# A change to a kernel

A Trainium2 kernel in Tile for eight cores. Each change is traced through the code before it is run; then its result is given, and at the end why.

## The inputs

From the reference program:

~~~python
kernel_name = 'mk_sandwich_d2_jaxref_r8_121982'
~~~

The reference program's inputs, by name, type and shape, before any split over the cores:

~~~text
L0_attn_X: bfloat16 [2, 1024, 128]
L0_attn_W_qkv: bfloat16 [128, 3072]
L0_attn_W_out: bfloat16 [1024, 128]
L0_ffn_norm_weight: bfloat16 [128]
L0_ffn_router_w: bfloat16 [8, 128]
L0_ffn_sw1: bfloat16 [128, 512]
L0_ffn_sb1: bfloat16 [512]
L0_ffn_sw2: bfloat16 [512, 128]
L0_ffn_sb2: bfloat16 [128]
L0_ffn_ew1: bfloat16 [8, 128, 512]
L0_ffn_eb1: bfloat16 [8, 512]
L0_ffn_ew2: bfloat16 [8, 512, 128]
L0_ffn_eb2: bfloat16 [8, 128]
L1_attn_Wq: bfloat16 [2048, 128]
L1_attn_Wk: bfloat16 [2048, 128]
L1_attn_Wv: bfloat16 [2048, 128]
L1_attn_Wo: bfloat16 [128, 2048]
L1_attn_lambda_q1: bfloat16 [8, 128]
L1_attn_lambda_k1: bfloat16 [8, 128]
L1_attn_lambda_q2: bfloat16 [8, 128]
L1_attn_lambda_k2: bfloat16 [8, 128]
L1_attn_rms_scale: bfloat16 [256]
L1_ffn_w1_w: bfloat16 [512, 128]
L1_ffn_w1_s: bfloat16 [512]
L1_ffn_w2_w: bfloat16 [512, 128]
L1_ffn_w2_s: bfloat16 [512]
L1_ffn_h1_w: bfloat16 [512, 512]
L1_ffn_h1_s: bfloat16 [512]
L1_ffn_h2_w: bfloat16 [512, 512]
L1_ffn_h2_s: bfloat16 [512]
L1_ffn_w3_w: bfloat16 [128, 512]
L1_ffn_w3_s: bfloat16 [128]
~~~

## The kernel

This version passes the check below. Parts that the changes do not touch are left out, as marked.

~~~python
import math
import concourse.bass as bass
from concourse import mybir
from concourse.masks import make_identity
AF = mybir.ActivationFunctionType
ALU = mybir.AluOpType
AX = mybir.AxisListType.X
ENG = mybir.EngineType
BF, F16, F32, I32, U32 = (
    mybir.dt.bfloat16,
    mybir.dt.float16,
    mybir.dt.float32,
    mybir.dt.int32,
    mybir.dt.uint32,
# ... lines 15 to 32 left out
    return spec
class Clock:
    def __init__(self):
# ... lines 36 to 51 stand in the diff
            return 500.0 if n <= 64 else 150 + 1.1 * n
        n = max([n] + [i.free_size() for i in ins if not i.dtype == BF])
        return 70 + (1.05 if wide else 0.55) * n + 60 * sum(1 for i in ins if i.free_size() == 1)
    def see(self, e, name, a, kw):
        aps = [v for v in a if isinstance(v, bass.AP)]
        out = kw.get("out")
        if out is None:
# ... lines 59 to 61 left out
        ins = aps + [v for k, v in kw.items() if isinstance(v, bass.AP) and k not in ("out", "accum_out")]
        outs = [out] + ([kw["accum_out"]] if kw.get("accum_out") is not None else [])
# ... lines 64 to 78 left out
        self.mark = max(self.mark, end + lat)
# ... lines 80 to 87 left out
            return r
        return call
class Stream:
# ... lines 91 to 96 stand in the diff
    V, S, G, T = Engine(ck, "D", nc.vector), Engine(ck, "A", nc.scalar), Engine(ck, "G", nc.gpsimd), Engine(ck, "P", nc.tensor)
    out = outs[0]
    with (
        tc.tile_pool(name="cst", bufs=1) as cst,
        tc.tile_pool(name="ps", bufs=1, space=bass.MemoryType.PSUM) as ps,
    ):
        cur = {}
        bank = {}
        def free_at(tag):
            n = bank.get(tag, [None])[0]
            return max(ck.w.get(n, 0.0), ck.r.get(n, 0.0))
        def ptile(tag, shape, dt=F32):
            n = 2 if tag == "S" else 1
            t = ps.tile(shape, dt, name="ps" + tag, tag=tag, bufs=n)
            q = bank.setdefault(tag, [])
            if len(q) == n:
                ck.r[t[:].name] = free_at(tag)
                q.pop(0)
            q.append(t[:].name)
            return t
        def wk(shape, dt, name, **kw):
            return cur["wk"].tile(shape, dt, name=name, **kw)
# ... lines 119 to 131 left out
        G.memset(rows[:], 0.0)
# ... lines 133 to 179 left out
        id32 = cst.tile([128, 128], F32, name="id32")
        make_identity(nc, id32[:])
        ones32 = cst.tile([128, 128], F32, name="ones32")
# ... lines 183 to 187 left out
        mhalf = cst.tile([128, 8], F32, name="mhalf")
        G.memset(mhalf[:], -0.5)
        onesb = cst.tile([128, 1], BF, name="onesb")
# ... lines 191 to 195 left out
        for r in range(2):
            G.memset(cbt[r][:, 8:9], 1.0)
        idb = cst.tile([128, 128], BF, name="idb")
        idh = cst.tile([128, 128], F16, name="idh")
        V.tensor_copy(idb[:], id32[:])
        V.tensor_copy(idh[:], id32[:])
        ident = {F32: id32, BF: idb, F16: idh}
# ... lines 203 to 214 left out
        held = {}
        side_tags = ["A", "B"]
        timed = [False]
        slots = [False]
        def now():
            return ck.t["P"]
        def acq(*tags):
            while True:
                free = [t for t in tags if not held.get(t) and (not timed[0] or free_at(t) <= now() + 150)]
                if free:
                    t = min(free, key=free_at)
                    held[t] = True
                    return t
                yield POLL
        def rel(t):
            held[t] = False
        def run(g):
            while True:
                try:
                    next(g)
                except StopIteration as e:
                    return e.value
        side = []
        def add(gen, prio, low=False):
            side.append(Stream(gen, prio, low))
            side.sort(key=lambda x: x.prio)
        def pump(lo=-1, hi=99):
            for x in list(side):
                if not lo <= x.prio <= hi or x.gate > now() + 50 or ck.t["D"] > now() + (500 if x.low else 2500):
                    continue
                ck.mark = 0.0
                print("STEP %d %s"%(now(), x.gen.gi_code.co_name))
                try:
                    y = next(x.gen)
                except StopIteration:
                    side.remove(x)
# ... lines 251 to 259 stand in the diff
                return True
            return False
        def wait_for(cond):
            n = 0
            while not cond():
                if not pump():
                    ck.t["P"] += 50
                    n += 1
                    assert n < 20000, [(x.gen.gi_code.co_name, x.gate, now()) for x in side]
        def fill(end, slack, urgent=900):
            first = True
            while first or now() + 300 < end + slack:
                if pump():
                    first = False
                elif now() + 50 < end:
                    ck.t["P"] += 50
                else:
                    break
            while now() + 300 < end + urgent and pump(0, 1.5):
                pass
        def evac(dst, src):
            if timed[0] and not slots[0] and ck.t["A"] < ck.t["D"] + 100:
                S.copy(dst, src)
            else:
                V.tensor_copy(dst, src)
        def exchange(dst, src, pattern, kind):
            with tc.collective(replica_groups=GROUPS, shared_outs=[dst[:]], sems=1) as cc:
                (recv,) = cc.sems
                inc = cc.remote_dma_broadcast_einops(dst[:], src, remote_sem=recv, **{kind: pattern})
                cc.wait_inc(recv, inc, acquire=[dst[:]])
            ck.t["G"] = max(ck.t["G"], ck.w.get(src.name, 0.0)) + 300
            ck.w[dst[:].name] = ck.t["G"] + 3300
        def network(safe):
            D0 = F32 if safe else F16
            D1 = F32 if safe else BF
            sfx = "s" if safe else "f"
            NW = 514 if safe else 520
            def guard():
                sq = wk([128, 384], BF, "sq", bufs=1)
                acc = wk([128, 2], F32, "sqacc")
                S.activation(sq[:], W[:], AF.Square, accum_out=acc[:, 0:1])
                S.activation(sq[:, 0:128], Wo0[:], AF.Square, accum_out=acc[:, 1:2])
                pg = ptile("E", [128, 2, 128])
                for i in range(2):
                    T.matmul(pg[:, i, :], lhsT=W[:, i:384:3], rhs=W[:, i:384:3], start=True, stop=True)
                yield
                gr = wk([128, 2, 128], BF, "gr", bufs=1)
                V.tensor_tensor(out=gr[:], in0=pg[:], in1=bd[:].unsqueeze(1).to_broadcast([128, 2, 128]), op=ALU.mult)
                pf = ptile("B", [128, 2])
                T.matmul(pf[:], lhsT=ones32[:], rhs=acc[:], start=True, stop=True)
                pm = ptile("O", [128, 2, 128])
                T.matmul(pm[:, 0, :], lhsT=gr[:, 0, :], rhs=gr[:, 1, :], start=True, stop=True)
                T.matmul(pm[:, 1, :], lhsT=gr[:, 1, :], rhs=gr[:, 0, :], start=True, stop=True)
# ... lines 313 to 324 left out
                pt = ptile("B", [128, 2])
# ... lines 326 to 351 left out
            xc = [st([128, 128], F32, "xc", tag="xc%d" % b) for b in range(2)]
            mu = [st([128, 2], F32, "mu", tag="mu%d" % b) for b in range(2)]
# ... lines 354 to 360 left out
            def norm0(b, half, fast):
                sl = slice(4 * half, 4 * half + 4)
                cs = range(4 * half, 4 * half + 4)
                s6 = wk([128, 4, 6], F32, "s6")
                rs = wk([128, 4], F32, "rs0", bufs=2)
                ve = wk([128, 4], F32, "ve0")
# ... lines 367 to 386 left out
            def flip0(b, half, h, tag, eng):
                pt = ptile(tag, [128, 4, 128], D0)
# ... lines 389 to 448 left out
            def safe_probs(score, scale):
# ... lines 450 to 455 left out
                V.tensor_scalar(out=nm[:], in0=m[:], scalar1=-scale, scalar2=0.0, op0=ALU.mult, op1=ALU.add)
# ... lines 457 to 459 left out
                for n in range(2):
                    pt = ptile("A", [128, 4, 128])
                    for c in range(4):
                        T.transpose(pt[:, c, :], e[:, 4 * n + c, :], id32[:])
                    V.tensor_copy(pT[:, 4 * n : 4 * n + 4, :], pt[:])
                return pT
            snd, rcv = [None, None], [None, None]
            def send_tile(b):
                snd[b] = st([128, 8, 128], D0, "snd", tag="snds" if safe else "snd%d" % b)
            def normalize(Os):
                On = wk([128, 4, 128], D0, "On", tag="On" + sfx)
# ... lines 471 to 473 left out
                for j in range(2):
                    V.tensor_tensor(out=On[:, :, 64 * j : 64 * j + 64], in0=Os[j][:, :, 0:64], in1=rl[:, j, :].unsqueeze(2).to_broadcast([128, 4, 64]), op=ALU.mult)
                return On
            def post0(b, qh, On):
                t = yield from acq(*side_tags)
                pt = ptile(t, [128, 4, 128], D0)
                for g in range(4):
                    T.transpose(pt[:, g, :], On[:, g, :], ident[D0][:])
                OT = wk([128, 4, 128], D0, "OT", tag="OT" + sfx)
                V.tensor_copy(OT[:], pt[:])
                rel(t)
                yield
                t = yield from acq(*side_tags)
                po = ptile(t, [128, 4, 128])
                for g in range(4):
                    T.matmul(po[:, g, :], lhsT=OT[:, g, :], rhs=Wod[:], start=True, stop=True)
                if qh == 0:
                    send_tile(b)
                V.tensor_copy(snd[b][:, 4 * qh : 4 * qh + 4, :], po[:])
                rel(t)
                if qh == 1:
                    rcv[b] = st([128, 8, 128], D0, "rcv", tag="rcvs" if safe else "rcv%d" % b)
                    exchange(rcv[b], snd[b][:], "R p S f -> S p R f", "rearrange")
            def l0_safe(b):
                for qh in range(2):
                    Os = [ptile("OE"[j], [128, 4, 65]) for j in range(2)]
                    for j in range(2):
                        hs = slice(64 * j, 64 * j + 64)
                        for g in range(4):
                            pT = safe_probs(lambda s, n: T.matmul(s[:, n, :], lhsT=QT[b][hs, 4 * qh + g, :], rhs=KT[b][hs, 4 * n : 4 * n + 4, :], start=True, stop=True), SC0)
                            for c in range(8):
# ... lines 505 to 548 stand in the diff
            for b in range(2):
                src1[b] = st([128, 258], D1, "src1", tag="src1%d" % b)
# ... lines 551 to 566 stand in the diff
                V.tensor_scalar(out=nT[:], in0=pn[:], scalar1=vec[:, 36:37], scalar2=0.0, op0=ALU.mult, op1=ALU.add)
                rel(t)
# ... lines 569 to 575 stand in the diff
                    T.matmul(pl[:], lhsT=nT[:], rhs=vec[:, 37:45], start=True, stop=True)
                    z = wk([128, 8], F32, "z", tag="z%d" % b, bufs=1)
                    V.tensor_scalar(out=z[:], in0=pl[:], scalar1=-1.0, scalar2=80.0, op0=ALU.mult, op1=ALU.min)
                    rel(t)
# ... lines 580 to 589 left out
                    V.max_index(out=ix[:], in_max=mx[:], in_values=pr[:])
                    sm = wk([128, 1], F32, "sm", tag="sm%d" % b, bufs=1)
                    V.tensor_scalar(out=sm[:], in0=mx[:, 0:1], scalar1=mx[:, 1:2], scalar2=1e-6, op0=ALU.add, op1=ALU.add)
# ... lines 593 to 612 stand in the diff
                    yield from router()
                te = yield from acq(*reversed(side_tags))
# ... lines 615 to 621 stand in the diff
                    for c in range(4):
                        T.matmul(ph[:, c, :], lhsT=ew1[:, e, c * 128 : (c + 1) * 128], rhs=nTb[:], start=True, stop=e not in PE_BIAS)
                        if e in PE_BIAS:
                            T.matmul(ph[:, c, :], lhsT=rows[0:36, :], rhs=idb[0:36, 4 * e + c : 4 * e + c + 1].to_broadcast([36, 128]), start=False, stop=True)
                    hb = wk([128, 4, 128], BF, "hb", tag="hb%d" % (0 if not timed[0] else b), bufs=4)
                    if e in PE_BIAS and timed[0] and (not slots[0] or ck.t["A"] < ck.t["D"] - 1500):
                        S.activation(hb[:], ph[:], AF.Relu)
                    elif e in PE_BIAS:
                        V.tensor_scalar(out=hb[:], in0=ph[:], scalar1=0.0, scalar2=0.0, op0=ALU.max, op1=ALU.add)
                    else:
                        V.tensor_tensor(out=hb[:], in0=ph[:], in1=nb1[:, 4 * e : 4 * e + 4].unsqueeze(2).to_broadcast([128, 4, 128]), op=ALU.max)
                    hbs[e] = hb
                    rel(t)
                def w2(e):
                    for c in range(4):
                        T.matmul(eo[:, e % 4, :], lhsT=hbs[e][:, c, :], rhs=ew2[:, e, c, :], start=(c == 0), stop=(c == 3 and e < 8))
                    if e == 8:
                        T.matmul(eo[:, 0, :], lhsT=cT[:], rhs=cbias[:], start=False, stop=True)
                def fold(e):
                    na = wk([128, 128], F32, "facc", tag="facc%d" % b, bufs=3)
                    if e == 0:
                        V.tensor_scalar(out=na[:], in0=eo[:, 0, :], scalar1=cb[:, 0:1], scalar2=0.0, op0=ALU.mult, op1=ALU.add)
                    else:
                        V.scalar_tensor_tensor(out=na[:], in0=eo[:, e % 4, :], scalar=cb[:, e : e + 1], in1=acc[0][:], op0=ALU.mult, op1=ALU.add)
                    acc[0] = na
                done = [0]
                def folds(n):
# ... lines 649 to 687 stand in the diff
                for mq in range(4):
                    t = yield from acq(*side_tags)
                    pq = ptile(t, [128, 4, 128])
                    for i in range(4):
                        m = 4 * mq + i
                        T.matmul(pq[:, i, :], lhsT=com["t"][:, m // 2, (m % 2) * 128 : (m % 2) * 128 + 128], rhs=src1[b][:, 130:258], start=True, stop=True)
                    qt = st([128, 4, 128], D1, "q1", tag="q1%d%s" % (mq, "s" if safe else "%d" % b))
                    evac(qt[:], pq[:])
                    Q1[b][mq] = qt
                    rel(t)
# ... lines 698 to 703 left out
            def l1_exp(i, s):
                b, o, c = i // 16, i // 8 % 2, i % 8
                pt = cur["pp"].tile([128, 8, 128], BF, name="P", tag="P", bufs=20)
# ... lines 707 to 713 stand in the diff
                    tu = yield from (acq("O", "E") if slots[0] or safe else acq("O", "E", "A", "B"))
                    U = ptile(tu, [128, 2, 129])
                    for i in range(2):
                        if safe:
                            qm = Q1[b][h // 2][:, (2 * h + i) % 4, :]
                            pT = safe_probs(lambda s, n: [T.matmul(s[:, n, 128 * k : 128 * k + 128], lhsT=qm, rhs=ag[b][:, 4 * n + k, 130:258], start=True, stop=True) for k in range(4)], SC1)
                        for c in range(8):
# ... lines 721 to 782 stand in the diff
                yield
                ta = yield from acq(*side_tags)
# ... lines 785 to 791 left out
                V.scalar_tensor_tensor(out=gg[:], in0=th[:], scalar=1.0, in1=pa[:], op0=ALU.add, op1=ALU.mult)
                rel(ta)
                t = yield from acq(*side_tags)
# ... lines 795 to 798 left out
                hb = wk([128, 4, 128], BF, "hb1", tag="hb1%d" % b, bufs=1)
                V.scalar_tensor_tensor(out=hb[:], in0=gg[:], scalar=0.5, in1=pc[:], op0=ALU.mult, op1=ALU.mult)
                rel(t)
                return hb
            def ffn1_b(b, hb):
                for wT in (h1T, h2T):
                    t = yield from acq(*side_tags)
                    pa = ptile(t, [128, 4, 128])
                    for oc in range(4):
                        for ic in range(4):
                            T.matmul(pa[:, oc, :], lhsT=wT[:, ic, oc * 128 : (oc + 1) * 128], rhs=hb[:, ic, :], start=(ic == 0), stop=(ic == 3))
                    hb = wk([128, 4, 128], BF, "hb2", tag="hb2%d" % b)
                    S.activation(hb[:], pa[:], AF.Gelu)
                    rel(t)
                    yield
                t = yield from acq(*side_tags)
# ... lines 815 to 825 stand in the diff
                cs = st([128, NW], D1, "cs")
                if safe:
# ... lines 828 to 836 left out
                t = yield from acq(*side_tags)
                pw = ptile(t, [128, 2, 128], D1)
                for e in range(2):
                    T.transpose(pw[:, e, :], wo[:, e * 128 : (e + 1) * 128], ident[D1][:])
                rsc = wk([128, 2], F32, "rsc")
                V.tensor_scalar(out=rsc[:], in0=vec[:, 62:64], scalar1=1.0 - LAMBDA_INIT, scalar2=0.0, op0=ALU.mult, op1=ALU.add)
                woT = wk([128, 2, 128], D1, "woT", tag="woT" + sfx, bufs=1)
                V.tensor_tensor(out=woT[:], in0=pw[:], in1=rsc[:].unsqueeze(2).to_broadcast([128, 2, 128]), op=ALU.mult)
                rel(t)
                yield
                t = yield from acq(*side_tags)
# ... lines 848 to 856 left out
                V.tensor_tensor(out=ll[:], in0=vec[:, 64:68:2], in1=vec[:, 65:68:2], op=ALU.mult)
                if safe:
                    V.tensor_copy(cs[:, 0:256], pa[:, 0:2, :].rearrange("p a b -> p (a b)"))
                    G.memset(cs[:, 513:514], 0.0)
# ... lines 861 to 863 left out
                rel(t)
                yield
                t = yield from acq(*side_tags)
                pl = ptile(t, [128, 2])
                T.matmul(pl[:], lhsT=ones32[:], rhs=ll[:], start=True, stop=True)
                le = wk([128, 2], F32, "le")
                V.tensor_scalar(out=le[:], in0=pl[:], scalar1=38.0, scalar2=0.0, op0=ALU.min, op1=ALU.add)
                rel(t)
# ... lines 872 to 875 left out
                tail = cs[:, 512:514] if safe else cs[:, 512:516].bitcast(F32)
                V.tensor_scalar(out=tail[:, 0:1], in0=ex[:, 0:1], scalar1=ex[:, 1:2], scalar2=LAMBDA_INIT, op0=ALU.subtract, op1=ALU.add)
                if not safe:
                    t = yield from acq(*side_tags)
                    pn = ptile(t, [128, 2, 128])
# ... lines 881 to 899 left out
                    pt = ptile(t, [128, 2])
# ... lines 901 to 914 left out
                tails = com["t"][:, :, 512:514] if safe else com["t"][:, :, 512:516].bitcast(F32)
                V.tensor_copy(lam[:], tails[:, :, 0])
                com["lam"] = lam
                if not safe:
                    oks = wk([128, 8], F32, "oks")
                    V.tensor_copy(oks[:], tails[:, :, 1])
# ... lines 921 to 923 left out
                    t = yield from acq(*side_tags)
                    pt = ptile(t, [128, 2])
                    T.matmul(pt[0:1, 0:1], lhsT=om[:], rhs=ones32[:, 0:1], start=True, stop=True)
                    V.tensor_scalar(out=fi[:], in0=pt[0:1, 0:1], scalar1=127.5, scalar2=0.0, op0=ALU.is_lt, op1=ALU.add)
                    rel(t)
            def prep_vec():
                t = yield from acq(*side_tags)
                pv = ptile(t, [128, 128], BF)
                T.transpose(pv[:], rows[:], idb[:])
                V.tensor_copy(vec[:], pv[:, 0:68])
                V.tensor_copy(vecb[:], pv[:, 0:36])
                V.tensor_scalar(out=nb1[:], in0=vec[:, 0:36], scalar1=-1.0, scalar2=0.0, op0=ALU.mult, op1=ALU.add)
                rel(t)
                yield
            def prep_ffn0():
                z = wk([128, 36, 9], BF, "zb", bufs=1)
                G.memset(z[:], 0.0)
                es = [e for e in range(9) if e not in PE_BIAS]
                for e in es:
                    G.tensor_copy(z[:, 4 * e : 4 * e + 4, e], vecb[:, 4 * e : 4 * e + 4])
                yield ew2
                t = yield from acq(*side_tags)
                pb = ptile(t, [128, 128])
                for e in es:
                    for c in range(4):
                        T.matmul(pb[0:9, :], lhsT=z[:, 4 * e + c, :], rhs=ew2[:, e, c, :], start=(e == es[0] and c == 0), stop=(e == es[-1] and c == 3))
                V.tensor_tensor(out=cbias[:], in0=pb[0:9, :], in1=b2[:], op=ALU.add)
                rel(t)
                cbdone["done"] = True
                return
                yield
            def prep_ffn1():
                dg = cur["st"].tile([128, 17, 128], BF, name="dg")
                for k in range(0, 17, 4):
                    yield
                    n = min(4, 17 - k)
                    V.tensor_tensor(out=dg[:, k : k + n, :], in0=idb[:].unsqueeze(1).to_broadcast([128, n, 128]), in1=vec[:, 45 + k : 45 + k + n].unsqueeze(2).to_broadcast([128, n, 128]), op=ALU.mult)
                yield w3n
                jobs = []
                for n, k0, dst in ((w1n, 0, w1T), (w2n, 4, w2T)):
                    jobs.append(([n[:, c, :] for c in range(4)], [k0 + c for c in range(4)], dst[:].rearrange("p (a b) -> p a b", a=4)))
                for n, k0, dst in ((h1n, 8, h1T), (h2n, 12, h2T)):
                    for oc in range(4):
                        jobs.append(([n[:, oc, 128 * c : 128 * c + 128] for c in range(4)], [k0 + oc] * 4, dst[:, :, oc * 128 : (oc + 1) * 128]))
                jobs.append(([w3n[:, 128 * c : 128 * c + 128] for c in range(4)], [16] * 4, w3T[:]))
                for blocks, ks, dst in jobs:
                    t = yield from acq(*side_tags)
                    pt = ptile(t, [128, 4, 128])
                    for c in range(4):
# ... lines 973 to 979 stand in the diff
                for b in range(2):
                    run(head_late(b)) if b else (head(b), proj(b, 0, 1, QT[b], gam[:], "A", "v"), own(b))
                    l0_safe(b)
                    if b == 0:
                        run(prep_l1())
                    run(ffn0(b))
# ... lines 986 to 992 stand in the diff
            timed[0] = True
            for t, at in ((x[0], 2.6), (W, 2.8), (Wo0, 2.9), (x[1], 3.5), (rows, 10), (wq1, 17), (wk1, 17.5), (wv1, 18), (wo1, 18.5), (ew2, 24), (b2, 25), (ew1, 27), (w1n, 28), (w2n, 28), (h1n, 28), (h2n, 28), (w3n, 28.5)):
                ck.w[t[:].name] = at * 1000.0
            def prep():
                yield rows
                yield from prep_vec()
                add(prep_ffn1(), 9, True)
                add(prep_l1(), 3.5)
            def tail_q0():
                t = yield from acq(*side_tags)
                proj(0, 0, 1, QT[0], gam[:], t, "v")
                rel(t)
                yield
# ... lines 1006 to 1016 left out
            def l0_values(i):
# ... lines 1018 to 1023 left out
                ck.t["P"] += 109
                if c == 7:
                    return normalize(Os[0])
            def post(i, On):
                b, qh = i // 16, i // 8 % 2
                yield On
                yield from post0(b, qh, On)
# ... lines 1031 to 1056 stand in the diff
                head(0)
                add(tail_q0(), 2)
# ... lines 1059 to 1064 stand in the diff
                        vnext = 0
                    pt = cur["pp"].tile([128, 2, 512], BF, name="P", tag="P", bufs=20)
                    S.activation(pt[:], ss.pop(i)[:], AF.Exp, scale=SC0)
                    print("EST0", i, ck.t["A"]-900)
                    P[0][i] = pt
                    end = ck.t["A"]
                    while vnext < i and (vnext % 8 or vnext == 0 or vnext < i - 1):
                        On = l0_values(vnext)
                        if On is not None:
                            add(post(vnext, On), 0)
                        vnext += 1
                    if i == 5:
                        own(0)
# ... lines 1078 to 1089 stand in the diff
                wait_for(lambda: ag[0] is not None and com.get("lam") is not None)
                qd = [False, False]
                def queries(b):
                    yield from l1_q(b)
                    yield ag[b]
                    qd[b] = True
# ... lines 1096 to 1101 stand in the diff
                add(both(1), 4)
                for i in range(32):
                    b, o, c = i // 16, i // 8 % 2, i % 8
# ... lines 1105 to 1107 left out
                    print("EST1", i, ck.t["A"]-900)
                    end = ck.t["A"]
                    if c == 7:
                        add(values(b, o), 0)
                    if not asked and ag[1] is not None:
                        asked = True
                        add(queries(1), 1)
                    if i == 14:
                        while not qd[1]:
                            if not asked and ag[1] is not None:
                                asked = True
                                add(queries(1), 1)
                            wait_for(lambda: qd[1] or (not asked and ag[1] is not None))
                    pump(0, 0)
                    pump(0.5, 3.5)
                    pump(0.5, 3.5)
                    fill(end, 200, 0)
                    if i + 2 < 32:
# ... lines 1126 to 1134 stand in the diff
            tc.tile_pool(name="fpp", bufs=1) as cur["pp"],
        ):
            network(False)
        held.clear()
        v = nc.values_load(fi[0:1, 0:1], min_val=0, max_val=1)
        with tc.If(v != 0):
            with (
                tc.tile_pool(name="sst", bufs=1) as cur["st"],
                tc.tile_pool(name="swk", bufs=1) as cur["wk"],
            ):
                network(True)
~~~

## The check

Each version is built for the chip and then run in the instruction-level simulator with its race detector on. The run must end, and the outputs must be finite and agree with the reference within bounds. A version can fail by a data race, a semaphore race, a deadlock, NaN or inf, wrong values, a read of memory that it has not written, or a refusal by the build. The simulator fills memory that was never written with NaN and refuses most reads of bytes that still belong to an earlier tile. Tile gives a tile its slot at its first write; tiles of one tag take their slots in the order in which the code first writes them, while other ready work may be reordered; a deadlock over slots is found when the kernel is built.

## Change 1, to the kernel above

~~~diff
--- before.py
+++ after.py
@@ -36,16 +36,17 @@
         self.t = {"P": 0.0, "A": 0.0, "D": 0.0, "G": 0.0}
         self.w, self.r, self.by = {}, {}, {}
         self.mark = 0.0
+        self.rate = 1.95
     def cost(self, e, name, out, ins, kw):
         n = out.free_size()
         wide = out.dtype == F32 or any(str(i.space).endswith("PSUM") for i in ins)
         if e == "P":
             l = kw.get("lhsT", ins[0])
             if l.dtype == F32:
-                return 2.1 * n + 60
+                return 4.1 * n / self.rate + 60
             if l.shape[0] == 64:
                 return 186.0
-            return n / 1.95 + (11 if n == 65 else 2)
+            return n / self.rate + (11 if n == 65 else 2)
         if e == "A":
             return 60 + 0.83 * n
         if e == "G":
@@ -91,6 +92,7 @@
     def __init__(self, gen, prio, low=False):
         self.gen, self.prio, self.low, self.gate = gen, prio, low, 0.0
 POLL = "poll"
+GO = "go"
 def kernel(tc, ins, outs):
     nc = tc.nc
     ck = Clock()
@@ -251,9 +253,9 @@
                     return True
                 if y is None:
                     x.gate = ck.mark
-                elif y is POLL:
+                elif y is POLL or y is GO:
                     x.gate = 0.0
-                    if ck.mark == 0.0:
+                    if ck.mark == 0.0 and y is POLL:
                         continue
                 else:
                     x.gate = ck.w.get(y[:].name, 0.0)
@@ -505,44 +507,50 @@
                                 T.matmul(Os[j][:, g, :], lhsT=pT[:, c, :], rhs=Va[b][:, c, j, :], start=(c == 0), stop=(c == 7))
                     run(post0(b, qh, normalize(Os)))
             var = [None, None]
-            def advance(b, o, eps, dt, name):
-                s6 = wk([128, 6], F32, "as6", tag="as6%d" % b)
+            def advance(b, o, eps, dt, name, into=None):
+                def small(n, w=1):
+                    return wk([128, w], F32, n, tag="%s%d" % (n, b))
+                s6 = small("as6", 6)
                 V.bn_stats(s6[:], o)
+                mv = small("amv", 2)
+                V.bn_aggr(mv[:], s6[:])
+                ve = small("ave")
+                V.tensor_scalar(out=ve[:], in0=mv[:, 1:2], scalar1=1e-5, scalar2=0.0, op0=ALU.add, op1=ALU.add)
+                r = small("ar")
+                G.tensor_tensor(out=r[:], in0=ve[:], in1=mhalf[:, 0:1], op=ALU.pow)
+                last = eps is None
+                if last:
+                    d = wk([128, 128], F32, "ad", tag="ad%d" % b)
+                    V.tensor_scalar(out=d[:], in0=o, scalar1=mv[:, 0:1], scalar2=0.0, op0=ALU.subtract, op1=ALU.add)
+                    xm = wk([128, 128], F32, "axm", tag="axm%d" % b)
+                    V.tensor_scalar(out=xm[:], in0=xc[b][:], scalar1=mu[b][:, 0:1], scalar2=0.0, op0=ALU.add, op1=ALU.add)
+                    x4 = wk([128, 128], BF, name, tag="%s%d" % (name, b))
+                    V.scalar_tensor_tensor(out=x4[:], in0=d[:], scalar=r[:], in1=xm[:], op0=ALU.mult, op1=ALU.add)
+                    return x4
                 junk = wk([128, 128], F32, "junk", bufs=1)
-                cov = wk([128, 1], F32, "cov", tag="cov%d" % b)
+                cov = small("cov")
                 V.scalar_tensor_tensor(out=junk[:], in0=o, scalar=2.0 / 128.0, in1=xc[b][:], op0=ALU.mult, op1=ALU.mult, accum_out=cov[:])
-                mv = wk([128, 2], F32, "amv", tag="amv%d" % b)
-                V.bn_aggr(mv[:], s6[:])
-                ve = wk([128, 1], F32, "ave", tag="ave%d" % b)
-                V.tensor_scalar(out=ve[:], in0=mv[:, 1:2], scalar1=1e-5, scalar2=0.0, op0=ALU.add, op1=ALU.add)
-                r = wk([128, 1], F32, "ar", tag="ar%d" % b)
-                G.tensor_tensor(out=r[:], in0=ve[:], in1=mhalf[:, 0:1], op=ALU.pow)
-                yield
                 pv = mu[b][:, 1:2] if var[b] is None else var[b][:]
-                vpe = wk([128, 1], F32, "vpe", tag="vpe%d" % b)
-                V.tensor_scalar(out=vpe[:], in0=pv, scalar1=eps or 0.0, scalar2=0.0, op0=ALU.add, op1=ALU.add)
-                q = wk([128, 1], F32, "aq", tag="aq%d" % b)
+                vpe = small("vpe")
+                V.tensor_scalar(out=vpe[:], in0=pv, scalar1=eps, scalar2=0.0, op0=ALU.add, op1=ALU.add)
+                q = small("aq")
                 V.tensor_scalar(out=q[:], in0=mv[:, 1:2], scalar1=r[:], scalar2=cov[:], op0=ALU.mult, op1=ALU.add)
-                s = wk([128, 1], F32, "as", tag="as%d" % b)
-                if eps is not None:
-                    v2 = wk([128, 1], F32, "av2", tag="av2%d" % b)
-                    V.tensor_scalar(out=v2[:], in0=q[:], scalar1=r[:], scalar2=vpe[:], op0=ALU.mult, op1=ALU.add)
-                    G.tensor_tensor(out=s[:], in0=v2[:], in1=mhalf[:, 0:1], op=ALU.pow)
+                s = small("as")
+                v2 = small("av2")
+                V.tensor_scalar(out=v2[:], in0=q[:], scalar1=r[:], scalar2=vpe[:], op0=ALU.mult, op1=ALU.add)
+                G.tensor_tensor(out=s[:], in0=v2[:], in1=mhalf[:, 0:1], op=ALU.pow)
                 t = wk([128, 128], F32, "at", tag="at%d" % b)
                 V.tensor_scalar(out=t[:], in0=o, scalar1=mv[:, 0:1], scalar2=r[:], op0=ALU.subtract, op1=ALU.mult)
-                if eps is None:
-                    x4 = wk([128, 128], BF, name)
-                    V.scalar_tensor_tensor(out=x4[:], in0=t[:], scalar=mu[b][:, 0:1], in1=xc[b][:], op0=ALU.add, op1=ALU.add)
-                    return x4
                 xn = wk([128, 128], F32, "xn%d" % b, tag="xn%d" % b, bufs=2)
                 V.tensor_tensor(out=xn[:], in0=t[:], in1=xc[b][:], op=ALU.add)
                 xc[b] = xn
-                vn = wk([128, 1], F32, "vn%d" % b, tag="vn%d" % b, bufs=2)
+                vn = small("vn")
                 V.tensor_scalar(out=vn[:], in0=q[:], scalar1=r[:], scalar2=pv, op0=ALU.mult, op1=ALU.add)
                 var[b] = vn
-                yield
-                h = wk([128, 128], dt, name, tag=name + sfx)
-                V.tensor_scalar(out=h[:], in0=xn[:], scalar1=s[:], scalar2=0.0, op0=ALU.mult, op1=ALU.add)
+                h = into
+                if h is None:
+                    h = wk([128, 128], dt, name, tag=name + sfx)[:]
+                V.tensor_scalar(out=h, in0=xn[:], scalar1=s[:], scalar2=0.0, op0=ALU.mult, op1=ALU.add)
                 return h
             ag = [None, None]
             src1 = [None, None]
@@ -551,16 +559,18 @@
                 G.memset(src1[b][:, 128:130], 1.0)
             def ffn0(b):
                 yield rcv[b]
+                while b and timed[0] and not free1[0]:
+                    yield POLL
                 t = yield from acq(*side_tags)
                 pf = ptile(t, [128, 128])
                 for k in range(8):
                     T.matmul(pf[:], lhsT=ident[D0][:], rhs=rcv[b][:, k, :], start=(k == 0), stop=(k == 7))
-                n = yield from advance(b, pf[:], 1e-13, F32, "n0")
+                n = advance(b, pf[:], 1e-13, F32, "n0")
                 rel(t)
                 yield
                 t = yield from acq(*side_tags)
                 pn = ptile(t, [128, 128])
-                T.transpose(pn[:], n[:], id32[:])
+                T.transpose(pn[:], n, id32[:])
                 nTb = wk([128, 128], BF, "nTb", tag="nTb%d" % b, bufs=1)
                 V.tensor_scalar(out=nTb[:], in0=pn[:], scalar1=vec[:, 36:37], scalar2=0.0, op0=ALU.mult, op1=ALU.add)
                 nT = wk([128, 128], F32, "nT", tag="nT%d" % b, bufs=1)
@@ -569,7 +579,7 @@
                 yield
                 cb = cbt[b]
                 cT = wk([9, 128], F32, "cT", tag="cT%d" % b, bufs=1)
-                routed = [False]
+                routed, turned = [False], [False]
                 def router():
                     t = yield from acq(*side_tags)
                     pl = ptile(t, [128, 8])
@@ -593,20 +603,20 @@
                     ixf = wk([128, 2], F32, "ixf", tag="ixf%d" % b, bufs=1)
                     V.tensor_copy(ixf[:], ix[:, 0:2])
                     V.reciprocal(sm[:], sm[:])
-                    yield
                     ws = wk([128, 2], F32, "ws", tag="ws%d" % b, bufs=1)
                     V.tensor_scalar(out=ws[:], in0=mx[:, 0:2], scalar1=sm[:], scalar2=0.0, op0=ALU.mult, op1=ALU.add)
                     c2 = wk([128, 8], F32, "c2", tag="c2%d" % b, bufs=1)
                     V.tensor_scalar(out=c2[:], in0=iota[:], scalar1=ixf[:, 1:2], scalar2=ws[:, 1:2], op0=ALU.is_equal, op1=ALU.mult)
                     V.tensor_scalar(out=cb[:, 0:8], in0=iota[:], scalar1=ixf[:, 0:1], scalar2=ws[:, 0:1], op0=ALU.is_equal, op1=ALU.mult)
                     V.tensor_tensor(out=cb[:, 0:8], in0=cb[:, 0:8], in1=c2[:], op=ALU.add)
+                    routed[0] = True
                     yield
                     t = yield from acq(*side_tags)
                     pc = ptile(t, [128, 128])
                     T.transpose(pc[0:9, :], cb[:], id32[:])
                     V.tensor_copy(cT[:], pc[0:9, :])
                     rel(t)
-                    routed[0] = True
+                    turned[0] = True
                 if timed[0]:
                     add(router(), 0.9 + b)
                 else:
@@ -615,7 +625,7 @@
                 eo = ptile(te, [128, 4, 128])
                 hbs, acc = {}, [None]
                 def ready_cb():
-                    return routed[0] and (not timed[0] or "done" in cbdone)
+                    return turned[0] and (not timed[0] or "done" in cbdone)
                 def w1(e):
                     t = yield from acq(*side_tags)
                     ph = ptile(t, [128, 4, 128])
@@ -649,39 +659,41 @@
                     while routed[0] and done[0] < n:
                         fold(done[0])
                         done[0] += 1
+                def out(e):
+                    while done[0] <= e - 4:
+                        folds(e - 3)
+                        if done[0] <= e - 4:
+                            yield POLL
+                    yield hbs[e]
+                    if e == 8:
+                        while not ready_cb():
+                            yield POLL
+                    w2(e)
+                    folds(e)
                 for e in range(9):
-                    if e >= 4:
-                        while done[0] <= e - 5:
-                            folds(e - 4)
-                            if done[0] <= e - 5:
-                                yield POLL
                     yield from w1(e)
-                    if e >= 1:
-                        if e >= 2:
-                            yield hbs[e - 1]
-                        w2(e - 1)
-                    folds(e - 1)
-                yield hbs[8]
-                while done[0] < 5 or not ready_cb():
-                    folds(8)
-                    yield POLL
-                w2(8)
-                folds(8)
+                    if e >= 2:
+                        yield from out(e - 2)
+                    else:
+                        yield GO
+                for e in (7, 8):
+                    yield from out(e)
                 yield
                 folds(9)
                 rel(te)
-                h = yield from advance(b, acc[0][:], 1e-5, D1, "h2")
-                G.tensor_copy(src1[b][:, 0:128], h[:])
+                h = advance(b, acc[0][:], 1e-5, D1, "h2", src1[b][:, 0:128])
                 yield
                 t = yield from acq(*side_tags)
                 pt = ptile(t, [128, 128], D1)
-                T.transpose(pt[:], h[:], ident[D1][:])
+                T.transpose(pt[:], h, ident[D1][:])
                 V.tensor_copy(src1[b][:, 130:258], pt[:])
                 rel(t)
                 ag[b] = st([128, 8, 258], D1, "ag", tag="ags" if safe else "ag%d" % b)
                 exchange(ag[b], src1[b][:], "R p f -> S p R f", "repeat")
+                free1[0] = True
             Q1 = [[None] * 4, [None] * 4]
             cbdone = {}
+            free1 = [False]
             P = [{}, {}]
             com = {}
             def l1_q(b):
@@ -707,7 +719,7 @@
                 S.activation(pt[:].rearrange("p a b -> p (a b)"), s[:].rearrange("p a b -> p (a b)"), AF.Exp, scale=SC1)
                 P[b][o, c] = pt
             oacc = [None, None]
-            def l1_values(b, o):
+            def l1_values(b, o, done=None):
                 Un = wk([128, 4, 128], D1, "Un", tag="Un" + sfx)
                 for hh in range(4):
                     h = 4 * o + hh
@@ -721,62 +733,55 @@
                             l = pT[:, c, :] if safe else P[b][o, c][:, 2 * hh + i, :]
                             T.matmul(U[:, i, :], lhsT=l, rhs=ag[b][:, c, 0:129], start=(c == 0), stop=(c == 7))
                         if i == 0:
-                            yield
+                            yield GO
                     rl = wk([128, 2], F32, "rl1")
                     V.reciprocal(rl[:], U[:, :, 128])
                     u2 = wk([128, 128], F32, "u2")
                     V.tensor_scalar(out=u2[:], in0=U[:, 1, 0:128], scalar1=rl[:, 1:2], scalar2=com["lam"][:, h : h + 1], op0=ALU.mult, op1=ALU.mult)
                     V.scalar_tensor_tensor(out=Un[:, hh, :], in0=U[:, 0, 0:128], scalar=rl[:, 0:1], in1=u2[:], op0=ALU.mult, op1=ALU.subtract)
                     rel(tu)
-                    yield
+                    if hh % 2 and done is not None:
+                        done(Un, hh // 2)
+                    if hh < 3:
+                        yield GO
                 return Un
-            def l1_project(b, o, Un):
+            def l1_project(b, o, Un, p):
                 cm = com["t"]
                 t = yield from acq(*side_tags)
-                pt = ptile(t, [128, 4, 128], D1)
-                for hh in range(4):
-                    T.transpose(pt[:, hh, :], Un[:, hh, :], ident[D1][:])
-                UT = wk([128, 4, 128], D1, "UT", tag="UT" + sfx)
+                pt = ptile(t, [128, 2, 128], D1)
+                for k in range(2):
+                    T.transpose(pt[:, k, :], Un[:, 2 * p + k, :], ident[D1][:])
+                UT = wk([128, 2, 128], D1, "UT", tag="UT" + sfx)
                 V.tensor_copy(UT[:], pt[:])
                 rel(t)
                 yield
                 t = yield from acq(*side_tags)
-                pg = ptile(t, [128, 4, 128])
-                for hh in range(4):
-                    T.matmul(pg[:, hh, :], lhsT=cm[:, 4 * o + hh, 256:384], rhs=UT[:, hh, :], start=True, stop=True)
-                TU = wk([128, 4, 128], D1, "TU", tag="TU" + sfx)
-                V.tensor_tensor(out=TU[:], in0=pg[:], in1=UT[:], op=ALU.mult)
-                rel(t)
-                yield
-                t = yield from acq(*side_tags)
-                pm = ptile(t, [128, 4])
-                one = ones32[:, 0:1] if safe else onesb[:]
-                for hh in range(4):
-                    T.matmul(pm[:, hh : hh + 1], lhsT=TU[:, hh, :], rhs=one, start=True, stop=True)
-                ms = wk([128, 4], F32, "ms")
-                V.tensor_scalar(out=ms[:], in0=pm[:], scalar1=1.0 / 256.0, scalar2=1e-5, op0=ALU.mult, op1=ALU.add)
-                rel(t)
-                rr = wk([128, 4], F32, "rr")
-                G.tensor_tensor(out=rr[:], in0=ms[:], in1=mhalf[:, 0:4], op=ALU.pow)
-                t = yield from acq(*side_tags)
-                pb = ptile(t, [128, 4, 128])
-                for hh in range(4):
-                    T.matmul(pb[:, hh, :], lhsT=UT[:, hh, :], rhs=cm[:, 4 * o + hh, 384:512], start=True, stop=True)
-                yield
-                for hh in range(4):
+                pg = ptile(t, [128, 2, 256])
+                for k in range(2):
+                    T.matmul(pg[:, k, :], lhsT=UT[:, k, :], rhs=cm[:, 4 * o + 2 * p + k, 256:512], start=True, stop=True)
+                ms = wk([128, 2], F32, "ms")
+                tu = wk([128, 128], F32, "junk2", bufs=1)
+                for k in range(2):
+                    V.scalar_tensor_tensor(out=tu[:], in0=pg[:, k, 0:128], scalar=1.0 / 256.0, in1=Un[:, 2 * p + k, :], op0=ALU.mult, op1=ALU.mult, accum_out=ms[:, k : k + 1])
+                me = wk([128, 2], F32, "me")
+                V.tensor_scalar(out=me[:], in0=ms[:], scalar1=1e-5, scalar2=0.0, op0=ALU.add, op1=ALU.add)
+                rr = wk([128, 2], F32, "rr")
+                G.tensor_tensor(out=rr[:], in0=me[:], in1=mhalf[:, 0:2], op=ALU.pow)
+                yield
+                for k in range(2):
                     na = wk([128, 128], F32, "oacc%d" % b, tag="oacc%d" % b, bufs=2)
                     if oacc[b] is None:
-                        V.tensor_scalar(out=na[:], in0=pb[:, hh, :], scalar1=rr[:, hh : hh + 1], scalar2=0.0, op0=ALU.mult, op1=ALU.add)
+                        V.tensor_scalar(out=na[:], in0=pg[:, k, 128:256], scalar1=rr[:, k : k + 1], scalar2=0.0, op0=ALU.mult, op1=ALU.add)
                     else:
-                        V.scalar_tensor_tensor(out=na[:], in0=pb[:, hh, :], scalar=rr[:, hh : hh + 1], in1=oacc[b][:], op0=ALU.mult, op1=ALU.add)
+                        V.scalar_tensor_tensor(out=na[:], in0=pg[:, k, 128:256], scalar=rr[:, k : k + 1], in1=oacc[b][:], op0=ALU.mult, op1=ALU.add)
                     oacc[b] = na
                 rel(t)
             def ffn1_a(b):
-                h3 = yield from advance(b, oacc[b][:], 1e-5, BF, "h3")
+                h3 = advance(b, oacc[b][:], 1e-5, BF, "h3")
                 yield
                 t = yield from acq(*side_tags)
                 pt = ptile(t, [128, 128], BF)
-                T.transpose(pt[:], h3[:], idb[:])
+                T.transpose(pt[:], h3, idb[:])
                 h3T = wk([128, 128], BF, "h3T")
                 V.tensor_copy(h3T[:], pt[:])
                 rel(t)
@@ -815,11 +820,11 @@
                 po = ptile(t, [128, 128])
                 for ic in range(4):
                     T.matmul(po[:], lhsT=hb[:, ic, :], rhs=w3T[:, ic, :], start=(ic == 0), stop=(ic == 3))
-                x4 = yield from advance(b, po[:], None, BF, "x4")
+                x4 = advance(b, po[:], None, BF, "x4")
                 rel(t)
                 return x4
             def finish(b, x4):
-                fin = wk([128, 8, 128], BF, "fin", bufs=1)
+                fin = wk([128, 8, 128], BF, "fin", tag="fin%d" % (0 if safe else b), bufs=1)
                 exchange(fin, x4[:], "R p f -> S p R f", "repeat")
                 nc.sync.dma_start(out=out[b].rearrange("(r p) f -> p r f", p=128), in_=fin[:])
             def prep_l1():
@@ -973,7 +978,7 @@
                         T.matmul(pt[:, c, :], lhsT=blocks[c], rhs=dg[:, ks[c], :], start=True, stop=True)
                     evac(dst, pt[:])
                     rel(t)
-                    yield
+                    yield GO
             if safe:
                 timed[0] = False
                 side_tags[:] = ["A", "B", "E", "O"]
@@ -986,7 +991,8 @@
                     run(l1_q(b))
                     for o in range(2):
                         Un = run(l1_values(b, o))
-                        run(l1_project(b, o, Un))
+                        for p in range(2):
+                            run(l1_project(b, o, Un, p))
                     x4 = run(ffn1_b(b, run(ffn1_a(b))))
                     finish(b, x4)
                 return
@@ -1031,26 +1037,25 @@
                 if qh == 1:
                     add(ffn0(b), 1 + b)
             oct_done = [0]
-            left = [2, 2]
+            left = [4, 4]
             blocks = [0]
             tails = [0]
-            def project(b, o, Un):
+            def project(b, o, Un, p):
                 yield Un
-                yield from l1_project(b, o, Un)
+                yield from l1_project(b, o, Un, p)
                 left[b] -= 1
             def values(b, o):
-                Un = yield from l1_values(b, o)
+                yield from l1_values(b, o, lambda Un, p: add(project(b, o, Un, p), 1))
                 oct_done[0] += 1
-                add(project(b, o, Un), 1)
             def both(b):
                 while left[b]:
                     yield POLL
+                while b and not exps_done[0]:
+                    yield POLL
                 hb = yield from ffn1_a(b)
-                tails[0] += 1
-                while tails[0] < 2 or not exps_done[0]:
+                while not exps_done[0]:
                     yield POLL
-                print("ESTT", b, now())
-                fins[b] = yield from ffn1_b(b, hb)
+                finish(b, (yield from ffn1_b(b, hb)))
             fins = [None, None]
             exps_done = [False]
             with tc.manual_schedule(engines={ENG.PE, ENG.Activation, ENG.DVE}):
@@ -1059,6 +1064,7 @@
                 add(prep(), 3)
                 own0 = [False]
                 slots[0] = True
+                ck.rate = 1.95
                 ss = {0: l0_scores(0), 1: l0_scores(1)}
                 for i in range(32):
                     if i == 0:
@@ -1078,12 +1084,14 @@
                     if i == 14:
                         wait_for(lambda: ready1[0])
                     if i == 16:
-                        add(prep_ffn0(), 4)
+                        add(prep_ffn0(), 8)
                     fill(end, 500)
                     if i + 2 < 32:
                         ss[i + 2] = l0_scores(i + 2)
+                    pump(0, 1.5)
                 On = l0_values(31)
                 slots[0] = False
+                ck.rate = 1.3
                 add(post(31, On), 0)
                 side_tags[:] = ["A", "O", "E", "B"]
                 P[0].clear()
@@ -1096,6 +1104,7 @@
                 add(queries(0), 0)
                 wait_for(lambda: qd[0])
                 slots[0] = True
+                ck.rate = 1.95
                 ss = {0: l1_scores(0), 1: l1_scores(1)}
                 asked = False
                 add(both(0), 4)
@@ -1126,9 +1135,8 @@
                         ss[i + 2] = l1_scores(i + 2)
                 exps_done[0] = True
                 slots[0] = False
+                ck.rate = 1.3
                 wait_for(lambda: not side)
-                for b in range(2):
-                    finish(b, fins[b])
         with (
             tc.tile_pool(name="fst", bufs=1) as cur["st"],
             tc.tile_pool(name="fwk", bufs=2) as cur["wk"],
~~~

### Trace

1. The hunks, in order.
- Clock: `self.rate`, used only in cost estimates.
- `GO`: a yield that polls without the `ck.mark` test.
- `advance`: a plain function now, with `small()` for [128,1] to [128,6] tiles, a `last` branch, and `into=`.
- `ffn0`: waits on `free1`, uses the AP `n`, splits `routed` from `turned`, moves W2 two experts behind W1 through `out(e)`, and has h2 written into `src1[b][:, 0:128]`.
- `l1_values`: a `done` callback per head pair.
- `l1_project`: works per pair; `pg` is [128,2,256], and `junk2`, `ms`, `me`, `rr` are small.
- `ffn1_a`, `ffn1_b`, `finish`: `x4` and `fin` get a tag per b.
- `prep_ffn1`: yields `GO`.
- Drivers: `left=[4,4]`, `finish` moves inside `both`, new rates and priorities.

2. `rate`, `GO` and priorities. They change the order in which Python emits instructions. `run()` ignores the yielded value, so the safe network is unaffected by `GO`. `4.1/1.95 = 2.10`, so the old fp32 estimate is kept at the default rate. This closes.

3. PSUM size of `pg`. [128,2,256] F32 is 512 x 4 = 2048 bytes, one bank. Each matmul writes 256 columns, at 0 or 256, with `start=True, stop=True`. The second `start` clears bits of the bank and not data, as the Trainium skill's PSUM page states, and neither half accumulates. The reads by `V.scalar_tensor_tensor(out=tu[:], in0=pg[:, k, 0:128], ... in1=Un[:, 2 * p + k, :]` take one PSUM input and one SBUF input, which is legal on VectorE.

4. Value of `ms`. Before: TU = (G^T-type product of UT) * UT, summed over partitions by a matmul with ones, divided by 256. Now: pg[:, k, 0:128] = UT.T @ cm[..., 256:384], which is Un times the matrix, multiplied by Un and summed along the free axis. If M is that matrix, the old sum is Un·(M^T Un) and the new one Un·(M Un-type) product, a quadratic form either way; transposing M leaves it the same. The rows land on token partitions, as `rr` needs. This closes.

5. W2 order. For e=0,1: `w1(e)` then `GO`. For e=2: w1(2), then out(0): `done[0] <= -4` is false, so w2(0) runs. At e=6, out(4): done must exceed 0, so fold(0) has read `eo[:, 0, :]` before w2(4) overwrites it. The last: out(8) needs done >= 5, so fold(4) has read slot 0, and then waits for `ready_cb()`, which needs `turned`, so `cT` exists. Groups in `eo` are emitted whole, so no open group has its bits cleared. `hb` has bufs=4 and at most three are live. This closes.

6. `routed[0] = True` moved ahead of the transpose. `fold` reads `cb[:, e:e+1]`; the last write, `V.tensor_tensor(out=cb[:, 0:8], ...)`, precedes the flag, and column 8 was memset. This closes.

7. `into=src1[b][:, 0:128]`. The fast tile is BF and the safe one F32, both equal to `D1` as the identity expects. VectorE writes it where GpSimd copied before; `exchange` reads the whole of `src1[b]`, after columns 128:130 are memset and 130:258 copied. This closes.

8. The `last` branch computes (o-mean)*r + (xc+mu): the same sum as before. Its `x4` has its own tag per b. `finish` moved into `both` uses `fin0`/`fin1` in the fast network and `fin0` in the safe network, where the second waits for the first DMA. This closes.

9. The `small` tiles. `small` is `wk([128, w], F32, n, tag="%s%d" % (n, b))`: it passes no `bufs`, so the pool's count applies. Fast: `tc.tile_pool(name="fwk", bufs=2)`. Safe: `tc.tile_pool(name="swk", bufs=1)`. Question: does any of these tiles live from one `advance` to the next? `as6`, `amv`, `ave`, `ar`, `cov`, `vpe`, `aq`, `as`, `av2` die inside a call, so one slot is enough; each successor only waits for finished readers.

10. `vn` does live on: `var[b] = vn`, and the next call takes `pv = ... var[b][:]`. The removed line was `vn = wk([128, 1], F32, "vn%d" % b, tag="vn%d" % b, bufs=2)`. The new one is `vn = small("vn")`, still with tag `vn0` for b=0.

11. Safe run with b=0. First call (`n0`, eps 1e-13): `var[0]` is None, pv = mu[0][:, 1:2], and vn#1 takes the only `vn0` slot in swk. Second call (`h2`, eps 1e-5): pv = vn#1. Then `V.tensor_scalar(out=vn[:], in0=q[:], scalar1=r[:], scalar2=pv, ...)` is the first write of vn#2, so vn#2 needs the slot here. The slot returns when every accessor of vn#1 has run, and this same instruction reads vn#1 through `scalar2=pv`. The instruction waits for a release that depends on itself.

12. Can something close it? `wk` forwards only its `**kw`, and no `bufs` is in it. `var` is local to `network`, so the safe network builds its own chain. The branch `eps is None` does not apply to `h2`. The neighbouring accumulators that read their predecessor keep explicit counts: `xn` bufs=2, `oacc` bufs=2, `facc` bufs=3. `tc.If(v != 0)` decides only at run time; its body is always built, so the allocation is always attempted.

13. Fast network: two slots for `vn0`. The second call writes vn#2 with vn#1 live; the third call (`h3`) writes vn#3 into vn#1's slot, whose last reader was call two. No cycle there.

14. Remaining places. `free1` is set at the end of `ffn0` whichever b; ffn0(1) polls on it before taking a PSUM tag, so it holds nothing. `UT`, `ms`, `me` and `rr` have one slot in safe mode and are used serially. `junk2` has one slot and is written by VectorE in order. No printed line shows an engine refusal.

15. Weighing. One fault stands: the `vn` tag in the one-slot safe pool, whose first write reads its own predecessor. It is independent of schedule and of input, and met while the kernel is built, before any run. The forecast is a slot deadlock at build.

Verdict before the run: it deadlocks (chance of passing: 4 in 100).

### Result

The version deadlocked.

~~~text
concourse.bass_interp.DeadlockException: Deadlock detected!
Tile vn_3439 (needed by I-3440, InstTensorScalarPtr from kernel.py::87) is waiting for a slot of tag 'vn0' of pool 'swk' (bufs=1); all of that tag's slots are held by vn_3243.
Tile ar_4190 (needed by I-4191, InstTensorTensor from kernel.py::87) is waiting for a slot of tag 'ar0' of pool 'swk' (bufs=1); all of that tag's slots are held by ar_3422.
If the tiles on a line above must be live at the same time, raise bufs= for their tag or give some of them another tag.
Core 0, ins I-4196, InstTensorScalarPtr from kernel.py::87 deadlocked waiting for instruction I-3440, InstTensorScalarPtr from kernel.py::87 to complete in instruction I-4196
Core 0, ins I-4198, InstTensorScalarPtr from kernel.py::87 deadlocked waiting for instruction I-4191, InstTensorTensor from kernel.py::87 to complete in instruction I-4198
Core 0, ins I-4208, InstTensorScalarPtr 
~~~

## Trying a fix

Steps 10 and 11 found it: `vn_3439`, first written by `I-3440`, is the successor and `vn_3243` the predecessor that it reads, in `swk` with `bufs=1`. `ar_4190` is a follower: `I-3440` also reads `r`, which keeps `ar_3422` held. The message is cut after `I-4198`.

~~~diff
--- before.py
+++ after.py
@@ -545,5 +545,5 @@
                 V.tensor_tensor(out=xn[:], in0=t[:], in1=xc[b][:], op=ALU.add)
                 xc[b] = xn
-                vn = small("vn")
+                vn = wk([128, 1], F32, "vn", tag="vn%d" % b, bufs=2)
                 V.tensor_scalar(out=vn[:], in0=q[:], scalar1=r[:], scalar2=pv, op0=ALU.mult, op1=ALU.add)
                 var[b] = vn
~~~

With two slots the new variance is written beside the one it reads; the third call takes the first slot, whose last reader is in call two. The `ar0` wait then ends too. The cost is one [128,1] slot per batch in `swk` and none in `fwk`, which already had two. A fault hidden behind the deadlock, such as a race in the moved `finish` calls or a wrong value, remains the main risk. Chance of passing: 87 in 100.

The patched version read memory that it had not written, or went out of bounds.

~~~text
concourse.bass_interp.WorkerFailure: Worker process crashed during simulation: 1 (exit code 1), 2 (exit code 1), 3 (exit code 1), 4 (exit code 1), 5 (exit code 1), 6 (exit code 1), 7 (exit code 1), 8 (exit code 1)
Worker 1 raised RuntimeError: Attempt to read data for sbuf tensor h2T_196 (id: 43) accessed memory that's uninitialized
(The other workers' errors are in this exception's `raised`, and on stderr.)
~~~

### A second try, on top of the first

The run shows that the first fault is gone: the build now passes, and another fault that it hid shows. Worker 1 reads `h2T_196` before it is written. `ffn1_b` reads `h2T` as its second `wT`. `prep_ffn1` writes it in its jobs 7 to 10 of 11, as a stream of priority 9, marked low. `both(0)` has priority 4 and tests only `left` and `exps_done`. The change dropped `while tails[0] < 2`, which held batch 0 until `ffn1_a(1)` was through, and its `yield GO` lines alter the turns; time alone had covered the weights. A repair must order every reader after the last job that writes the weight it reads. A flag set after the loop and polled in `both` ahead of `ffn1_a` also covers `w3T` and, likely, `w1T` and `w2T`; restoring `tails` would only restore the luck.

~~~diff
--- before.py
+++ after.py
@@ -695,4 +695,5 @@
             cbdone = {}
             free1 = [False]
+            wdone = [False]
             P = [{}, {}]
             com = {}
@@ -980,4 +981,5 @@
                     rel(t)
                     yield GO
+                wdone[0] = True
             if safe:
                 timed[0] = False
@@ -1049,5 +1051,5 @@
                 oct_done[0] += 1
             def both(b):
-                while left[b]:
+                while left[b] or not wdone[0]:
                     yield POLL
                 while b and not exps_done[0]:
~~~

No read of the five transposed weights can now be emitted before their last write. `both` polls with no PSUM tag held, and `pump` passes over a poller that emitted nothing, so `prep_ffn1` gets its turns even in the final `wait_for`. No tile is added. The safe network never calls `both`. The risk is the shifted emission order, a slot cycle in it, or a further fault behind this one. Chance of passing: 84 in 100.

The patched version passed the check.

The patched version passes, though it was not run on a chip. The first try's run had the `vn` patch alone and showed the deadlock gone; the last run adds only the flag, and the early read is gone. Which dropped wait or new yield exposed `h2T` stays unproven. The first message is cut inside its line on `I-4208`, not right after `I-4198`. The flag cures the early read and keeps `finish` inside `both`. It orders slightly more than the reported read needs: `ffn1_a` also waits for `h1T`, `h2T` and `w3T`, which only `ffn1_b` reads; polling before `ffn1_b` would cover these three. That `ffn1_a` reads `w1T` and `w2T` is a guess at left-out lines.

## Why change 1 failed

A tile gets its slot at its first write, as the check states, and one slot cannot hold two tiles that must be live together. The removed line's own `bufs=2` had protected the chain of variances from the one-slot pool.

A second fault lay behind it. A cross-stream read of a tile in the fast network is safe when the writing instructions are emitted first: Tile orders a read after writes already in the program and has nothing to wait for where they come later. The simulator then finds bytes never written. Before the change nothing tested that the weights were finished either; batch 0 reached `ffn1_b` only after batch 1's `ffn1_a` as well, which left the low stream more turns. The new order took that margin away, and a flag set after the last write replaces it with a condition.

On a chip. The build stops while the instructions are being ordered, so no program exists and nothing reaches a chip.

The trace in hindsight. The forecast of a deadlock at build was right, and steps 10 and 11 decided it. Step 9's finding that `ar` needs one slot stands: its wait ended with the `vn` repair alone. Step 12's statement that the body of `tc.If(v != 0)` is always built agrees with a stop in `swk`, and step 13's fast-network count is the one the patched version keeps.

Step 15's "One fault stands" did not hold. Step 2 noted that rates, `GO` and priorities change the order of emission, and then closed the point for the safe network only. The question it left open was whether each stream of the fast network is still emitted after its producers' writes. `both` never tested that for the weights, and in the new order the first try's run showed it. Step 14 did not look there either; the `junk2` and `free1` lines it cleared, and the `pg` lines of step 3, are unchanged in the patched version, which passed.

To carry over. When a helper replaces individual tile allocations, compare each old `bufs=` with what the helper passes, in every pool the code is built with. A tile whose first write reads its predecessor under the same tag needs at least two slots. When a change drops a wait or alters priorities between streams that emit instructions, check that something, such as a flag or the order of the code, still makes each reader's instructions come after the writes that they need.
